# A change to a kernel

A Trainium2 kernel in raw Bass. Each change is traced through the code before it is run; then its result is given, and at the end why.

## The inputs

From the reference program:

~~~python
kernel_name = 'mk_perceiver_d2_seqx_r2_c9a521'
~~~

The reference program's inputs, by name, type and shape:

~~~text
x: float32 [8, 64, 512]
ctx_1024: float32 [8, 512, 512]
mask_BxS2_ik0: int32 [8, 512]
L0_xattn_ln_gamma: float32 [512]
L0_xattn_ln_beta: float32 [512]
L0_xattn_w_q: float32 [512, 1024]
L0_xattn_w_kv: float32 [512, 2048]
L0_xattn_w_out: float32 [1024, 512]
L0_xattn_b_out: float32 [512]
L0_xattn_gate: float32 [1]
L0_attn_Wq: float32 [512, 512]
L0_attn_Wk: float32 [512, 512]
L0_attn_Wv: float32 [512, 512]
L0_attn_Wo: float32 [512, 512]
L0_attn_W_gamma: float32 [16]
L0_attn_b_gamma: float32 [16]
L0_attn_W_lambda: float32 [16]
L0_attn_b_lambda: float32 [16]
L0_ffn_positions: int32 [512]
L0_ffn_theta: float32 [32]
L0_ffn_gamma1: float32 [512]
L0_ffn_gamma2: float32 [512]
L0_ffn_q_w: float32 [512, 1024]
L0_ffn_q_b: float32 [1024]
L0_ffn_k_w: float32 [512, 1024]
L0_ffn_k_b: float32 [1024]
L0_ffn_v_w: float32 [512, 1024]
L0_ffn_v_b: float32 [1024]
L0_ffn_o_w: float32 [1024, 512]
L0_ffn_o_b: float32 [512]
L0_ffn_router_w: float32 [512, 31]
L0_ffn_router_b: float32 [31]
L0_ffn_sh_w1: float32 [512, 512]
L0_ffn_sh_b1: float32 [512]
L0_ffn_sh_w2: float32 [512, 512]
L0_ffn_sh_b2: float32 [512]
L0_ffn_re_w1: float32 [31, 512, 512]
L0_ffn_re_b1: float32 [31, 512]
L0_ffn_re_w2: float32 [31, 512, 512]
L0_ffn_re_b2: float32 [31, 512]
L1_xattn_Wq: float32 [512, 512]
L1_xattn_bq: float32 [512]
L1_xattn_Wk: float32 [512, 512]
L1_xattn_bk: float32 [512]
L1_xattn_Wv: float32 [512, 512]
L1_xattn_bv: float32 [512]
L1_xattn_Wo: float32 [512, 512]
L1_xattn_bo: float32 [512]
L1_attn_Wq: float32 [512, 512]
L1_attn_Wk: float32 [512, 512]
L1_attn_Wv: float32 [512, 512]
L1_attn_Wo: float32 [512, 512]
L1_attn_Wig: float32 [512, 4]
L1_attn_big: float32 [4]
L1_attn_Wfg: float32 [512, 4]
L1_attn_bfg: float32 [4]
L1_attn_norm_w: float32 [4, 128]
L1_attn_Wdown: float32 [512, 512]
L1_ffn_gate_w: float32 [512, 16]
L1_ffn_gate_b: float32 [16]
L1_ffn_w1: float32 [16, 512, 704]
L1_ffn_b1: float32 [16, 704]
L1_ffn_w3: float32 [16, 512, 704]
L1_ffn_b3: float32 [16, 704]
L1_ffn_w2: float32 [16, 704, 512]
L1_ffn_b2: float32 [16, 512]
L1_ffn_sw1: float32 [512, 1408]
L1_ffn_sb1: float32 [1408]
L1_ffn_sw3: float32 [512, 1408]
L1_ffn_sb3: float32 [1408]
L1_ffn_sw2: float32 [1408, 512]
L1_ffn_sb2: float32 [512]
~~~

## The kernel

This version passes the check below. Parts that the changes do not touch are left out, as marked.

~~~python
from contextlib import ExitStack
import concourse.bass as bass
from concourse import mybir
import numpy as np
P = 128
F32 = mybir.dt.float32
F32R = mybir.dt.float32r
I32 = mybir.dt.int32
U32 = mybir.dt.uint32
ALU = mybir.AluOpType
ACT = mybir.ActivationFunctionType
AX_X = mybir.AxisListType.X
NSEQ, SEQ, DIM, CTX = 8, 64, 512, 512
TOK = NSEQ * SEQ
NT = TOK // P
KT = DIM // P
# ... lines 17 to 29 left out
NW = 8
# ... lines 31 to 48 left out
        self.sem, self.n = sem, 0
    def up(self, by=1):
        self.n += by
        return by
class Shared:
    def __init__(self, sem, total, base=0):
        self.sem, self.total, self.base = sem, total, base
    def at(self, n):
        return self.base + n
    def then(self, total):
        return Shared(self.sem, total, self.base + self.total)
def build_program(nc, A, out_dram):
# ... lines 61 to 63 left out
    def sem(name):
        return ctx.enter_context(nc.semaphore(name))
    x = sbuf("x_tok", [P, NT, DIM])
    xn = sbuf("xn_tok", [P, NT, DIM])
# ... lines 68 to 83 left out
    ARENA = 23424
    EXPERTS_END = ARENA - 4 * DIM - 3 * KT * CTX
    arena = sbuf("arena", [P, ARENA])
    banks = [ctx.enter_context(nc.psum_tensor(f"bank{i}", [P, 512], F32)) for i in range(8)]
# ... lines 88 to 102 left out
    def row(name, j=0, n=None):
        a, w = ROWS[name]
        return rows[:, a + j:a + j + (w if n is None else n)]
# ... lines 106 to 109 left out
    def blocks(ap, n):
        return ap.rearrange("p (a b) -> p a b", a=n)
# ... lines 112 to 128 left out
    vec, sca, gps = Tally(sem("vector_own")), Tally(sem("scalar_own")), Tally(sem("gpsimd_own"))
# ... lines 130 to 161 left out
    weights, _filled = {}, [0] * NW
    for _use, _slot, _name, _chunk in LOADS:
        _filled[_slot] += 16
        weights[_use] = Weight(_slot, _name, _chunk, _filled[_slot])
    def load_weight(sp, use):
        w = weights[use]
        sp.dma_start(wslot[w.slot], w.source).then_inc(w.landed, 16)
# ... lines 169 to 172 left out
    def project_tokens(pe, out, lhs, w, j0, n, k0=0, start=True, stop=True):
        for k in range(KT):
            s = pe.matmul(out, lhs(k0 + k), w[:, k, j0:j0 + n], start=(start and k == 0), stop=(stop and k == KT - 1))
        return s
# ... lines 177 to 210 left out
    root_asked, root_done = sem("root_asked"), sem("root_done")
    asked_v, taken_a = Tally(root_asked), Tally(root_asked)
    def root_scalar(act, ap):
        taken_a.up()
        act.wait_ge(root_asked, taken_a.n)
        act.activation(ap, ap, ACT.Sqrt).then_inc(root_done, 1)
    def stat(slot, i):
        return norm_small[:, slot, i, :]
    def layer_statistics(dve, src, slot, i):
        st = stat(slot, i)
        dve.bn_stats(st[:, 0:6], src[:, i, :]).then_inc(vec.sem, vec.up())
        dve.wait_ge(vec.sem, vec.n)
        dve.bn_aggr(st[:, 6:8], st[:, 0:6]).then_inc(vec.sem, vec.up())
        dve.wait_ge(vec.sem, vec.n)
        dve.tensor_scalar(st[:, 8:9], st[:, 7:8], EPS_LN, None, ALU.add).then_inc(root_asked, asked_v.up())
        return asked_v.n
    def layer_scale(dve, src, dst, slot, i, root):
        st = stat(slot, i)
        dve.wait_ge(root_done, root)
        dve.reciprocal(st[:, 8:9], st[:, 8:9]).then_inc(vec.sem, vec.up())
        dve.wait_ge(vec.sem, vec.n)
        return dve.tensor_scalar(dst[:, i, :], src[:, i, :], st[:, 6:7], st[:, 8:9], ALU.subtract, ALU.mult)
    def layer_norm_vector(dve, src, dst, slot, i):
# ... lines 234 to 251 stand in the diff
    out_turned, xnT_a = sem("out_turned"), sem("xnT_a")
    TURN, TURN_IN1 = (1, 2, 3, 5, 6), 4
    def turn_tile(pe, src, i):
# ... lines 255 to 275 stand in the diff
    def output_vector(dve, use, finish, normalise):
        for i in range(NT):
            output_tile_vector(dve, use, i, banks[i % 3], finish, normalise)
    def output_tile_vector(dve, use, i, bank, finish, normalise):
        dve.wait_ge(out_mm, NT * use + i + 1)
        finish(i, bank).then_inc(out_read, 1)
        dve.wait_ge(out_read, NT * use + i + 1)
        normalise(i).then_inc(out_normed, 1)
    def output_scalar(act, use, roots):
        for i in range(NT + 1):
            if i < NT:
                roots(i)
            if i:
                turned_scalar(act, TURN[use], i - 1)
    def turned_scalar(act, turn, i):
        act.wait_ge(out_turned, NT * (turn - 1) + i + 1)
        act.copy(xnT[:, :, i * P:(i + 1) * P], blocks(banks[4 + i][:, :], KT)).then_inc(xnT_a, 1)
    def wait_xnT(e, turn, i=NT - 1):
        e.wait_ge(xnT_a, NT * (turn - 1) + i + 1)
    def finish_plain(dve):
        return lambda i, bank: dve.tensor_tensor(x[:, i, :], bank[:, :], x[:, i, :], ALU.add)
    ctx_in = sem("ctx_in")
    class CrossAttention:
        def __init__(self, layer, head_dim, scale, masked, with_bias, ctx_base, before=None):
# ... lines 300 to 305 left out
            L = Layout(SPLIT_ARENA)
# ... lines 307 to 309 left out
            if layer == 1:
                assert L.at <= EXPERTS_END
                L = Layout(EXPERTS_END)
            self.ctxT = L(KT, CTX)
            self.kT, self.v = [L(KT, CTX), kT1], [L(CTX // P, DIM), v1]
            self.prob = [L(CTX) for _ in range(2)] if masked else [xn[:, i, :] for i in range(2)]
            self.keep = [L(CTX) for _ in range(2)] if masked else []
            self.probT = [blocks(xn[:, i, :], CTX // P) for i in range(2, 4)]
# ... lines 318 to 333 left out
            self.place = {p: i for i, p in enumerate(self.through)}
# ... lines 335 to 353 left out
            def shared(name, total):
                return before.shared[name].then(total) if before else Shared(sem("cross_" + name), total)
# ... lines 356 to 371 left out
        def wait_split_source(self, e, s):
# ... lines 373 to 376 left out
            else:
                w = weights[f"x{self.layer}_{s[1]}{s[2] if self.parts > 1 else ''}"]
                e.wait_ge(w.landed, w.value)
# ... lines 380 to 388 left out
        def split_scalar(self, act, s):
            high, _, src = self.split_tensors(s)
            self.wait_split_source(act, s)
            act.copy(high, src).then_inc(self.high.sem, 1)
        def split_vector(self, dve, s):
            high, low, src = self.split_tensors(s)
            dve.wait_ge(self.high.sem, self.high.at(self.split_no[s]))
            dve.tensor_tensor(low, src, high, ALU.subtract).then_inc(self.low.sem, 1)
# ... lines 397 to 421 left out
        def kv_out(self, e, c, g, bank):
            e.wait_ge(self.kv_mm.sem, self.kv_mm.at(2 * KT * c + g + 1))
            if g < KT:
                if c >= 2:
                    e.wait_ge(self.scored.sem, self.scored.at((c - 1) * self.quads))
# ... lines 427 to 430 left out
        def kv_scalar(self, act, c, g, bank=None):
# ... lines 432 to 434 left out
            dst = self.kv_out(act, c, g, bank)
            if g < KT and self.with_bias:
                act.wait_ge(cols_in, 16)
                act.activation(dst, bank[:, :], ACT.Identity, bias=col("bk", g)).then_inc(self.kv_a.sem, 1)
            else:
                act.copy(dst, bank[:, :]).then_inc(self.kv_a.sem, 1)
        def kv_vector(self, dve, c, g):
            if self.evac[c, g][0] != "v":
                return
            dst = self.kv_out(dve, c, g, self.kv_bank(c, g))
            dve.tensor_copy(dst, self.kv_bank(c, g)[:, :]).then_inc(self.kv_v.sem, 1)
        def queries_tensor(self, pe, tiles):
            for m in tiles:
                bank = self.bank_free(pe, self.place["q", m])
                w = weights[f"x{self.layer}_q{m // KT if self.parts > 1 else ''}"]
                pe.wait_ge(w.landed, w.value)
                project_into(pe, bank[:, :], w.view, (m % KT) * P, P, lambda k: xnT[:, k, :]).then_inc(self.q_mm.sem, 1)
# ... lines 452 to 459 left out
        def blocks_gpsimd(self, pool):
# ... lines 461 to 463 left out
            for n, (c, u) in enumerate(self.units):
                pool.wait_ge(self.q_a.sem, self.q_a.at(u + 1))
                if n >= 2:
                    pool.wait_ge(self.scored.sem, self.scored.at(n - 1))
# ... lines 468 to 474 left out
        def scores_tensor(self, pe, n):
# ... lines 476 to 481 left out
            half = P // 2
# ... lines 483 to 497 left out
            last.then_inc(self.scored.sem, 1)
        def softmax_vector(self, dve, n):
            c, u = self.units[n]
            dve.wait_ge(self.scored.sem, self.scored.at(n + 1))
            for s in range(2):
                k = 2 * n + s
                bank, st, pr = banks[3 + s], self.stat[:, k % 4, :], self.prob[s]
                if self.masked:
                    dve.wait_ge(self.mask_made, c + 1)
                    if n >= 1:
                        dve.wait_ge(self.turned.sem, self.turned.at(k - 1))
                    dve.tensor_tensor_reduce(out=pr, in0=bank[:, :], in1=self.keep[c % 2], scale=1.0, scalar=-3.0e38,
                                             op0=ALU.add, op1=ALU.max, accum_out=st[:, 0:1]).then_inc(vec.sem, vec.up())
                else:
                    dve.reduce_max(st[:, 0:1], bank[:, :], AX_X).then_inc(vec.sem, vec.up())
                dve.wait_ge(vec.sem, vec.n)
                dve.tensor_scalar(st[:, 1:2], st[:, 0:1], -self.scale, None, ALU.mult).then_inc(self.topped.sem, 1)
            for s in range(2):
                k = 2 * n + s
                st, pr = self.stat[:, k % 4, :], self.prob[s]
                dve.wait_ge(self.exped.sem, self.exped.at(k + 1))
                dve.reciprocal(st[:, 3:4], st[:, 2:3]).then_inc(vec.sem, vec.up())
                dve.wait_ge(vec.sem, vec.n)
                dve.tensor_scalar(pr, pr, st[:, 3:4], None, ALU.mult).then_inc(self.normed.sem, 1)
        def softmax_scalar(self, act, n):
            for s in range(2):
                k = 2 * n + s
                st, pr = self.stat[:, k % 4, :], self.prob[s]
                source = pr if self.masked else banks[3 + s][:, :]
                act.wait_ge(self.topped.sem, self.topped.at(k + 1))
                if n >= 1:
                    act.wait_ge(self.turned.sem, self.turned.at(k - 1))
                act.activation(pr, source, ACT.Exp, bias=st[:, 1:2], scale=self.scale,
                               accum_out=st[:, 2:3]).then_inc(self.exped.sem, 1)
        def turn_tensor(self, pe, n):
            for s in range(2):
# ... lines 534 to 539 left out
                last.then_inc(self.turned.sem, 1)
        def turn_scalar(self, act, n):
            for s in range(2):
                act.wait_ge(self.turned.sem, self.turned.at(2 * n + s + 1))
                if n >= 1:
                    act.wait_ge(self.valued.sem, self.valued.at(n))
                act.copy(self.probT[s], blocks(banks[5 + s][:, :], CTX // P)).then_inc(self.probT_a.sem, 1)
# ... lines 547 to 646 left out
    x0.stat = small_layout()(4, 8)
    x1.stat = small_layout()(4, 8)
# ... lines 649 to 671 left out
    def cross0_scalar(act):
# ... lines 673 to 685 left out
        act.activation(tanh_gate, row("gate"), ACT.Tanh).then_inc(gate_a, 1)
        output_scalar(act, 0, lambda i: layer_norm_scalar(act, 0, i))
    def cross0_vector(dve):
        for s in x0.split_order[0:3 * KT]:
            x0.split_vector(dve, s)
        roots = []
        for i in range(NT):
            dve.wait_ge(x_in[i], 16)
            roots.append(layer_statistics(dve, x, 0, i))
        for i in range(NT):
            layer_scale(dve, x, xn, 0, i, roots[i]).then_inc(vec.sem, vec.up())
        dve.wait_ge(vec.sem, vec.n)
        roots = [layer_statistics(dve, xn, 1, i) for i in range(NT)]
        for i in range(NT):
            layer_scale(dve, xn, xn, 1, i, roots[i]).then_inc(first_normed, 1)
# ... lines 701 to 708 left out
        def finish_gated(i, bank):
            dve.wait_ge(rows_in, 16)
            dve.tensor_tensor(xn[:, i, :], bank[:, :], row("b_out"), ALU.add).then_inc(vec.sem, vec.up())
            dve.wait_ge(vec.sem, vec.n)
            dve.wait_ge(gate_a, 1)
            return dve.scalar_tensor_tensor(out=x[:, i, :], in0=xn[:, i, :], scalar=tanh_gate, in1=x[:, i, :],
                                            op0=ALU.mult, op1=ALU.add)
        output_vector(dve, 0, finish_gated, lambda i: layer_norm_vector(dve, x, xn, 0, i))
    def cross0_tensor(pe):
# ... lines 718 to 720 left out
        for i in range(NT):
            pe.wait_ge(first_normed, i + 1)
            for k in range(KT):
                s = pe.transpose(banks[4 + k][:, i * P:(i + 1) * P], xn[:, i, k * P:(k + 1) * P], ident[:, :])
# ... lines 725 to 728 left out
        pe.wait_ge(x0.out_v.sem, x0.out_v.at(len(x0.units)))
        output_tensor(pe, 0, x0.qT, ["x0_o0", "x0_o1"], xn)
    LIN_UNITS = [(i, j) for i in range(NT) for j in range(4)]
# ... lines 732 to 738 stand in the diff
    L = Layout()
    lin_qT, lin_vT, k_tok, yT = L(KT, TOK), L(KT, TOK), L(NT, DIM), L(KT, TOK)
    ksq = L(NT, DIM)
    decay = [L(KT, P) for _ in range(4)]
    L(3 * SEQ)
    decay += [L(KT, P) for _ in range(4)]
# ... lines 745 to 755 left out
    def linear_tensor(pe):
        w = weights["lin_k"]
        pe.wait_ge(w.landed, w.value)
        for i in range(NT):
            if i == NT - 1:
                turn_last(pe, 0, xn)
            wait_xnT(pe, TURN[0], i)
            project_tokens(pe, banks[LIN_K[i]][:, :], lambda k, i=i: xnT[:, k, i * P:(i + 1) * P], w.view, 0,
                           DIM).then_inc(lin_mm.sem, 1)
        for g, name in ((1, "lin_q"), (2, "lin_v")):
            w = weights[name]
            pe.wait_ge(w.landed, w.value)
            for m in range(KT):
                if g == 2:
                    pe.wait_ge(lin_v.sem, lin_v.at(NT))
                project_into(pe, banks[(4 * g + m) % 8][:, :], w.view, m * P, P, lambda k: xnT[:, k, :]).then_inc(lin_mm.sem, 1)
        pe.wait_ge(lin_a.sem, lin_a.at(1))
# ... lines 773 to 783 stand in the diff
            s.then_inc(lin_scored.sem, 1)
        def outcome(i):
            pe.wait_ge(lin_decayed.sem, lin_decayed.at(4 * i + 4))
            if i == 0:
                pe.wait_ge(lin_pool.sem, lin_pool.at(2))
            if i >= 2:
                pe.wait_ge(lin_out, i - 1)
            for hm in range(KT):
                for j in range(4):
                    r, h = 32 * j, 4 * hm + j
                    s = pe.matmul(banks[6 + i % 2][r:r + 32, hm * P:(hm + 1) * P], k_tok[:, i, 32 * h:32 * h + 32],
                                  decay[(4 * i + j) % 8][:, hm, :], start=True, stop=True)
            s.then_inc(lin_valued.sem, 1)
        for t in range(LN):
            i, j = LIN_UNITS[t]
# ... lines 799 to 801 left out
            if t >= 2:
                pe.wait_ge(lin_logged, t - 1)
            for hm in range(KT):
                c = i * HEADS + 4 * hm + j
# ... lines 806 to 818 stand in the diff
            dve.tensor_copy(k_tok[:, i, :], banks[LIN_K[i]][:, :]).then_inc(lin_v.sem, 1)
        dve.wait_ge(lin_pool.sem, lin_pool.at(1))
        dve.tensor_reduce(lg["n2"], by_head(ksq), AX_X, ALU.add).then_inc(gate_v.sem, 1)
# ... lines 822 to 831 left out
        s3 = blocks(lg["sum"], NT)
        for z, w, b in (("zg", "W_gamma", "b_gamma"), ("zl", "W_lambda", "b_lambda")):
            d3 = blocks(lg[z], NT)
            dve.tensor_tensor(d3, s3, over_middle(row(w), NT), ALU.mult).then_inc(vec.sem, vec.up())
            dve.wait_ge(vec.sem, vec.n)
            dve.scalar_tensor_tensor(out=d3, in0=d3, scalar=1.0 / 32, in1=over_middle(row(b), NT), op0=ALU.mult,
# ... lines 838 to 847 left out
        dve.tensor_scalar(lg["one_rho"], lg["one_rho"], -1.0, 1.0, ALU.mult, ALU.add).then_inc(lin_v.sem, 1)
        dve.wait_ge(lin_cum, 1)
        dve.tensor_copy(lg["minus_L"], banks[4][:, 0:G]).then_inc(vec.sem, vec.up())
# ... lines 851 to 863 stand in the diff
                if t >= 8:
# ... lines 865 to 875 stand in the diff
        for m in range(KT):
            act.wait_ge(lin_mm.sem, lin_mm.at(NT + m + 1))
            act.copy(lin_qT[:, m, :], banks[4 + m][:, :]).then_inc(lin_a.sem, 1)
# ... lines 879 to 886 left out
        def outcome(i):
            act.wait_ge(lin_valued.sem, lin_valued.at(i + 1))
            act.copy(yT[:, :, i * P:(i + 1) * P], blocks(banks[6 + i % 2][:, :], KT)).then_inc(lin_out, 1)
# ... lines 890 to 896 stand in the diff
            layer_norm_scalar(act, 0, i)
            rms_norm_scalar(act, i)
        output_scalar(act, 1, roots)
    def linear_gpsimd(pool):
# ... lines 901 to 905 left out
        for t in range(LN):
            i, j = LIN_UNITS[t]
            if t >= 4:
                pool.wait_ge(lin_logged, t - 3)
            pool.tensor_tensor(less[t % 4], over_middle(mask_ji[:, :], KT), over_last(blocks(lg["minus_L"], NT)[:, i, j::4], P),
# ... lines 911 to 913 left out
    self_scored, self_topped, self_exped = lin_scored.then(NT), Shared(sem("topped"), LN), lin_exped.then(LN)
    self_masked, self_inverse, self_normed = Shared(sem("masked"), LN), Shared(sem("inverse"), LN), sem("self_normed")
    self_turned, self_prob = Shared(sem("turned"), LN), Shared(sem("prob"), LN)
    self_valued, self_out = lin_valued.then(LN // 2), Shared(sem("out"), LN // 2)
    L = Layout()
# ... lines 919 to 924 stand in the diff
    pos, turns = L(SEQ), L(SEQ)
    self_oT = L(8, TOK)
    S = small_layout()
# ... lines 928 to 934 stand in the diff
        for n, waits in (("q1", (x0.low.sem, x0.low.at(x0.weight_split("k", 1)))), ("q2", (x0.low.sem, x0.low.at(x0.weight_split("v", 1)))),
                         ("k1", (out_mm, NT)), ("k2", (out_mm, NT)),
                         ("v0", (lin_mm.sem, lin_mm.at(NT))), ("v1", (lin_mm.sem, lin_mm.at(NT + KT))), ("o0", (lin_mm.sem, lin_mm.at(NT + 2 * KT))),
# ... lines 938 to 944 stand in the diff
            i, half = divmod(g, 2)
            w = weights[f"self_v{half}"]
            pe.wait_ge(w.landed, w.value)
            if g == 2:
                pe.wait_ge(self_a.sem, self_a.at(2 + 8 + ROPE_BANK.index(VALUE_BANK[g]) + 1))
            elif g > 2:
                pe.wait_ge(self_a.sem, self_a.at(4 * KT + g))
            project_tokens(pe, banks[VALUE_BANK[g]][:, :], lambda k, i=i: xnT[:, k, i * P:(i + 1) * P], w.view, 0,
                           DIM).then_inc(self_mm.sem, 1)
        wait_xnT(pe, TURN[1], 0)
        for g in VALUES_FIRST:
            values(g)
        turn_last(pe, 1, xn)
        wait_xnT(pe, TURN[1])
        n = 0
        for wa, wb in (("self_q1", "self_q2"), ("self_k1", "self_k2")):
            for m in range(KT):
                for name in (wa, wb):
                    w = weights[name]
                    pe.wait_ge(w.landed, w.value)
                    if n >= 6:
                        pe.wait_ge(self_a.sem, self_a.at(n - 5))
                    project_into(pe, banks[ROPE_BANK[n % 8]][:, :], w.view, m * P, P,
                                 lambda k: xnT[:, k, :]).then_inc(self_mm.sem, 1)
                    n += 1
        for g in VALUES_THEN:
            values(g)
        def scores(i):
            if i == 0:
                pe.wait_ge(rope_v, 8 * 2)
            else:
                pe.wait_ge(self_masked.sem, self_masked.at(4 * i))
            for hm in range(KT):
                for half, (qq, kk) in enumerate(((q1, k1), (q2, k2))):
                    for j in range(4):
                        r = 32 * j
                        s = pe.matmul(banks[j][:, hm * P:(hm + 1) * P], qq[r:r + 32, hm, i * P:(i + 1) * P],
                                      kk[r:r + 32, hm, i * P:(i + 1) * P], start=(half == 0), stop=(half == 1))
            s.then_inc(self_scored.sem, 1)
# ... lines 984 to 990 left out
        def outcome(pair):
            i = pair // 2
            if pair % 2 == 0:
                pe.wait_ge(self_a.sem, self_a.at(4 * KT + 2 * (i + 1)))
            if pair >= 1:
                pe.wait_ge(self_out.sem, self_out.at(pair))
            pe.wait_ge(self_prob.sem, self_prob.at(2 * pair + 2))
            for hm in range(KT):
                for half in range(2):
                    h, m = 4 * hm + 2 * (pair % 2) + half, 2 * pair + half
# ... lines 1001 to 1006 stand in the diff
            if t in VALUES_AT:
                values(VALUES_AT[t])
            if 2 <= t < LN + 2:
# ... lines 1010 to 1017 stand in the diff
        C1 = float(np.float32(6.28125))
        C2 = float(np.frombuffer((np.frombuffer(np.float32(2 * np.pi - C1).tobytes(), np.uint32)
                                  & np.uint32(0xFFFFF000)).tobytes(), np.float32)[0])
# ... lines 1021 to 1026 left out
        for dst, shift in ((sin, 0.0), (cos, PI / 2)):
# ... lines 1028 to 1033 left out
            src = ang
            for c in (C1, C2, C3):
                dve.wait_ge(vec.sem, vec.n)
                dve.scalar_tensor_tensor(out=dst, in0=turns, scalar=-c, in1=src, op0=ALU.mult,
                                         op1=ALU.add).then_inc(vec.sem, vec.up())
                src = dst
            dve.wait_ge(vec.sem, vec.n)
            if shift:
                dve.tensor_scalar(dst, dst, shift, None, ALU.add).then_inc(vec.sem, vec.up())
                dve.wait_ge(vec.sem, vec.n)
            dve.tensor_scalar(dst, dst, PI, -PI, ALU.min, ALU.max).then_inc(rope_angle, 1)
        ta = rope_tmp[0]
        for n in range(2 * KT):
            m, (o1, o2) = n % KT, ((q1, q2), (k1, k2))[n // KT]
            dve.wait_ge(self_a.sem, self_a.at(2 + 2 * n + 2))
            dve.wait_ge(rope_sin, 2)
            dve.tensor_tensor(by_seq(o1[:, m, :]), by_seq(ta), rope_cos, ALU.mult)
            dve.tensor_tensor(by_seq(o2[:, m, :]), by_seq(ta), rope_sn, ALU.mult).then_inc(vec.sem, vec.up())
            dve.wait_ge(vec.sem, vec.n)
            dve.wait_ge(rope_p.sem, rope_p.at(2 * n + 1))
# ... lines 1054 to 1060 stand in the diff
                if t >= 4:
                    dve.wait_ge(self_turned.sem, self_turned.at(t - 3))
                dve.tensor_tensor(pr, blocks(banks[t % 4][:, :], KT), over_middle(mask_ij[:, :], KT),
                                  ALU.add).then_inc(self_masked.sem, 1)
                dve.wait_ge(self_masked.sem, self_masked.at(t + 1))
                dve.tensor_reduce(self_mx[:, u, :], pr, AX_X, ALU.max).then_inc(vec.sem, vec.up())
                dve.wait_ge(vec.sem, vec.n)
                dve.tensor_scalar(self_mx[:, u, :], self_mx[:, u, :], -SELF_SCALE, None, ALU.mult).then_inc(self_topped.sem, 1)
            if 1 <= t <= LN:
# ... lines 1070 to 1087 stand in the diff
            act.activation(ap, ap, ACT.Sin).then_inc(rope_sin, 1)
        def values(g):
            i, half = divmod(g, 2)
            act.wait_ge(self_mm.sem, self_mm.at(g + 1 if g < 2 else 4 * KT + g + 1))
            act.copy(v_tok[:, i, half * DIM:(half + 1) * DIM], banks[VALUE_BANK[g]][:, :]).then_inc(self_a.sem, 1)
        for g in VALUES_FIRST:
            values(g)
        ta, tb = rope_tmp[0:2]
        for n in range(2 * KT):
# ... lines 1097 to 1100 left out
            act.wait_ge(cols_in, 16)
            act.activation(ta, banks[ROPE_BANK[(2 * n) % 8]][:, :], ACT.Identity, bias=col(ba, m)).then_inc(self_a.sem, 1)
            act.wait_ge(self_mm.sem, self_mm.at(2 + 2 * n + 2))
# ... lines 1104 to 1110 stand in the diff
                for hm in range(KT):
                    s = act.activation(pr[:, hm, :], pr[:, hm, :], ACT.Exp, bias=self_mx[:, u, hm:hm + 1],
                                       scale=SELF_SCALE, accum_out=self_sm[:, u, hm:hm + 1])
# ... lines 1114 to 1126 stand in the diff
        for n in range(2 * KT):
            pool.wait_ge(self_a.sem, self_a.at(2 + 2 * n + 2))
            pool.wait_ge(rope_sin, 2)
# ... lines 1130 to 1133 left out
        for m in range(LN):
# ... lines 1135 to 1138 left out
    moe_sems = {n: sem("moe_" + n) for n in (
        "routed", "shifted", "exped", "gates", "ranked", "slots", "counted", "over", "turned", "gatesT", "bias_mm",
# ... lines 1141 to 1145 left out
    class Experts:
        def __init__(self, layer, n, chosen, hidden_tiles, last_first, L, S, before=None):
# ... lines 1148 to 1162 left out
            self.gather = [arena[:, ARENA - (i + 1) * DIM:ARENA - i * DIM] for i in range(4)]
            self.totals = {"routed": 1, "shifted": 1, "exped": 1, "gates": 1, "ranked": 1, "slots": 2, "counted": 1,
                           "over": 1, "turned": 1, "gatesT": 1, "bias_mm": NT, "bias_v": NT,
# ... lines 1166 to 1170 left out
            self.s = {k: Shared(moe_sems[k], self.totals[k], base[k]) for k in self.totals}
# ... lines 1172 to 1184 left out
        def route_tile(self, pe, i, name, bank):
            w, n = weights[name], self.n
            pe.wait_ge(w.landed, w.value)
            return project_tokens(pe, bank[:, i * n:(i + 1) * n], lambda k: xnT[:, k, i * P:(i + 1) * P], w.view, 0, n)
# ... lines 1189 to 1227 left out
        def place_tensor(self, pe, rank_bank, count_bank, turn_bank):
# ... lines 1229 to 1241 left out
            s.then_inc(self.raised("turned"), 1)
# ... lines 1243 to 1274 left out
        def place_scalar(self, act, turn_bank):
            self.wait(act, "turned", 1)
# ... lines 1277 to 1338 left out
        def rows_vector(self, dve, ex):
# ... lines 1340 to 1342 left out
            dve.tensor_copy(self.tokT[ex % 2], blocks(banks[ex % 2][:, :], KT)).then_inc(self.raised("tok_v"), 1)
        def down_tensor(self, pe, ex, w2):
            if ex >= 2:
                self.wait(pe, "out_a", ex - 1)
            pe.wait_ge(w2.landed, w2.value)
# ... lines 1348 to 1368 left out
        def combine_gpsimd(self, pool):
            self.wait(pool, "slots", 2)
            self.wait_stored(pool)
            for j in range(NT * self.chosen):
                i, k = divmod(j, self.chosen)
                buf, landed, _ = self.back_buffer(j)
# ... lines 1375 to 1378 left out
                pool.indirect_dma_start(
                    out=buf, out_offset=None, in_=expert_out[self.layer],
                    in_offset=bass.IndirectOffsetOnAxis(ap=self.first_at[:, i, k:k + 1], axis=0)).then_inc(landed, 16)
        def combine_vector(self, dve, i):
            for k in range(self.chosen):
                j = i * self.chosen + k
                buf, landed, value = self.back_buffer(j)
                dve.wait_ge(landed, value)
# ... lines 1387 to 1489 left out
        def rest_vector(self, dve, activate=None):
            r = self.r
            self.rest_begin(dve)
            for ex in range(self.n):
                for c in range(3):
# ... lines 1495 to 1497 left out
                    dve.tensor_copy(self.tokT_long[:, :, c * P:(c + 1) * P],
                                    blocks(banks[0][:, :], KT)).then_inc(r["v"], 1)
# ... lines 1500 to 1535 left out
    sh_mm, sh_a = Shared(sem("sh_mm"), KT + NT), Shared(sem("sh_a"), KT)
    sh_v, sh_pool = Shared(sem("sh_v"), NT), Shared(sem("sh_pool"), NT)
    x1_normed = sem("in1_normed")
    L = Layout()
# ... lines 1540 to 1549 left out
    def plain_tensor(pe, g):
        m, bank = g % KT, banks[g % KT]
        if g < KT:
            project_into(pe, bank[:, :], weights["x1_k"].view, m * P, P, lambda k: x1.ctxT[:, k, :]).then_inc(x1.kv_mm.sem, 1)
# ... lines 1554 to 1556 left out
    def experts0_sync(sp):
        for name, waits in (("sh_w1", (self_mm.sem, self_mm.at(17))), ("sh_w2", (self_mm.sem, self_mm.at(18))), ("router", (self_mm.sem, self_mm.at(23))),
                            ("e0_w1", (self_mm.sem, self_mm.at(24))), ("e0_w2", (out_mm, 3 * NT)), ("x1_k", (self_mm.sem, self_mm.at(9))),
# ... lines 1560 to 1562 left out
        sp.wait_ge(out_mm, 3 * NT)
        x1.load_context(sp, 0)
        sp.wait_ge(out_normed, 3 * NT)
        sp.dma_start(token_rows.rearrange("(i p) d -> p i d", p=P), an[:, :, :]).then_inc(moe0.raised("rows_out"), 16)
        sp.dma_start(moe0.b2[0:E0, :], A["L0_ffn_re_b2"]).then_inc(b2_in, 16)
        moe0.list_sync(sp)
        def load_rest(e, ex, landed):
            for j in (1, 2):
                e.dma_start(wslot[j - 1], A[f"L0_ffn_re_w{j}"][ex]).then_inc(landed, 16)
        def rest(e):
            moe0.rest_sync(e, load_rest)
            e.wait_ge(moe0.r["mm"], moe0.down_mm(E0 - 1, 2))
            for name in ("x1_k", "x1_v"):
                e.dma_start(wslot[weights[name].slot], weights[name].source).then_inc(moe0.r["w_in"], 16)
        for ex in range(1, E0):
# ... lines 1578 to 1581 left out
            if ex == 1:
                sp.wait_ge(out_mm, 3 * NT)
# ... lines 1584 to 1597 left out
    def experts0_tensor(pe):
        w1 = weights["sh_w1"]
        def half_tile(m, half):
            pe.wait_ge(w1.landed, w1.value)
            c = half * TOK // 2
            return project_into(pe, banks[m][:, c:c + TOK // 2], w1.view, m * P, P, lambda k: xnT[:, k, c:c + TOK // 2])
        for i in range(NT - 1):
            wait_xnT(pe, TURN[2], i)
# ... lines 1606 to 1609 left out
        wait_xnT(pe, TURN[2])
# ... lines 1611 to 1613 left out
        for m in SH_ORDER[2:]:
            project_into(pe, banks[m][:, :], w1.view, m * P, P, lambda k: xnT[:, k, :]).then_inc(sh_mm.sem, 1)
        pe.wait_ge(weights["x1_k"].landed, weights["x1_k"].value)
# ... lines 1617 to 1622 left out
        pe.wait_ge(w.landed, w.value)
# ... lines 1624 to 1630 left out
        pe.wait_ge(weights["x1_v"].landed, weights["x1_v"].value)
# ... lines 1632 to 1639 left out
        for ex in range(E0):
            w1 = weights[f"e{ex}_w1"]
            pe.wait_ge(w1.landed, w1.value)
# ... lines 1643 to 1659 left out
    def experts0_vector(dve):
# ... lines 1661 to 1684 left out
        for i in range(NT):
            moe0.combine_vector(dve, i)
            layer_norm_vector(dve, x, xn, 0, i).then_inc(x1_normed, 1)
    def gelu0(act, ex, m, h, bank):
        return act.activation(h, bank, ACT.Gelu, bias=col("re_b1", HT0 * ex + m))
# ... lines 1690 to 1731 left out
    def experts0_gpsimd(pool):
        for i in range(NT):
            pool.wait_ge(out_normed, 2 * NT + i + 1)
            pool.tensor_tensor(xn[:, i, :], xn[:, i, :], an[:, i, :], ALU.add).then_inc(gps.sem, gps.up())
            pool.wait_ge(gps.sem, gps.n)
            pool.tensor_tensor(x[:, i, :], xn[:, i, :], x[:, i, :], ALU.add).then_inc(gps.sem, gps.up())
            pool.wait_ge(gps.sem, gps.n)
            pool.tensor_tensor(x[:, i, :], x[:, i, :], row("sh_b2"), ALU.add).then_inc(sh_pool.sem, 1)
# ... lines 1740 to 1757 left out
    def cross1_vector(dve):
        x1.attend_vector(dve)
        def finish_bias(i, bank):
            dve.tensor_tensor(xn[:, i, :], bank[:, :], row("bo"), ALU.add).then_inc(vec.sem, vec.up())
# ... lines 1762 to 1775 left out
    ls_exped, ls_floor, ls_weighted, ls_inverse = self_exped.then(NT), sem("ls_floor"), lin_decayed.then(NT), self_inverse.then(NT)
# ... lines 1777 to 1779 left out
    NH, SOFT_CAP = 4, 15.0
    L = Layout()
# ... lines 1782 to 1796 left out
    def lstm_tensor(pe):
        def gates(i):
            w = weights["lstm_ifg"]
            pe.wait_ge(w.landed, w.value)
            wait_xnT(pe, TURN[3], i)
# ... lines 1802 to 1805 left out
        pe.wait_ge(w.landed, w.value)
        project_tokens(pe, banks[1][:, :], lambda k: xnT[:, k, 0:P], w.view, 0, DIM).then_inc(ls_mm.sem, 1)
# ... lines 1808 to 1810 left out
        pe.wait_ge(w.landed, w.value)
        for m in range(KT):
            project_into(pe, banks[LS_Q[m]][:, :], w.view, m * P, P, lambda k: xnT[:, k, :]).then_inc(ls_mm.sem, 1)
# ... lines 1814 to 1817 left out
        pe.wait_ge(w.landed, w.value)
        for m in range(KT):
            if m >= 2:
                pe.wait_ge(ls_a.sem, ls_a.at(m - 1))
            project_into(pe, banks[LS_K[m]][:, :], w.view, m * P, P, lambda k: xnT[:, k, :]).then_inc(ls_mm.sem, 1)
        def project_tile(name, i, at):
            w = weights[name]
            pe.wait_ge(w.landed, w.value)
# ... lines 1826 to 1884 left out
    def lstm_vector(dve):
        dve.wait_ge(ls_mm.sem, ls_mm.at(2))
        dve.wait_ge(rows_in, 16)
        dve.tensor_tensor(ifg, blocks(banks[3][:, 0:8 * NT], NT), over_middle(row("b_ifg"), NT), ALU.add).then_inc(ls_gate_v.sem, 1)
# ... lines 1889 to 1897 left out
        roots = {}
        def centre(i):
            st = head_rstd[:, i * NH:(i + 1) * NH]
            dve.wait_ge(root_done, roots[i])
            dve.reciprocal(st, st).then_inc(vec.sem, vec.up())
# ... lines 1903 to 1907 left out
        for t in range(NT + 2):
# ... lines 1909 to 1928 left out
            if t < NT:
                i = t
                dve.wait_ge(ls_spread.sem, ls_spread.at(i + 1))
                dve.tensor_tensor(ls_D[i % 2], blocks(banks[i % 2][:, :], NH), mask_h, ALU.add).then_inc(ls_masked.sem, 1)
# ... lines 1933 to 1940 left out
            if 2 <= t:
# ... lines 1942 to 1956 left out
                dve.tensor_scalar(head_rstd[:, i * NH:(i + 1) * NH], head_mv[:, i * NH:(i + 1) * NH, 1], 1e-6, None,
                                  ALU.add).then_inc(root_asked, asked_v.up())
# ... lines 1959 to 1963 left out
    def lstm_scalar(act):
# ... lines 1965 to 1985 left out
        for t in range(NT + 2):
# ... lines 1987 to 1998 left out
            if 1 <= t <= NT:
# ... lines 2000 to 2005 left out
                act.copy(ls_CTb[n % 2], blocks(banks[2][:, :], NH)).then_inc(ls_CT.sem, 1)
# ... lines 2007 to 2009 left out
        for i in range(NT + 1):
            if i < NT:
                act.wait_ge(ls_hT_mm, i + 1)
                act.copy(ls_hT[:, :, i * P:(i + 1) * P], blocks(banks[2 + i % 2][:, :], KT)).then_inc(ls_hT_a, 1)
# ... lines 2014 to 2018 left out
    def lstm_gpsimd(pool):
        pool.wait_ge(rows_in, 16)
        def scale(i):
            pool.wait_ge(ls_a.sem, ls_a.at(1 + 2 * KT + OUTPUT_AT[i] + 1))
            pool.tensor_tensor(ls_o[:, i, :], ls_o[:, i, :], row("norm_w"), ALU.mult).then_inc(ls_scaled, 1)
# ... lines 2024 to 2031 left out
    L = Layout()
# ... lines 2033 to 2058 left out
    def dma_expert(sp, slot, kind, ex, landed):
        buf = slots1[slot]
        if kind == 2:
            full = (HT1 - 1) * DIM
            sp.dma_start(buf[:, 0:full], A["L1_w2_full"][ex]).then_inc(landed, 16)
            sp.dma_start(buf[:, full:full + DIM], A["L1_w2_last"][ex]).then_inc(landed, 16)
        else:
            sp.dma_start(buf[:, 0:KT * INTER1], A["L1_w1" if kind == 0 else "L1_w3"][ex]).then_inc(landed, 16)
    def load_expert(sp, n):
        dma_expert(sp, n % 8, n % 3, n // 3, expert_in[n % 8])
    def experts1_sync(sp):
        sp.wait_ge(x1.q_mm.sem, x1.q_mm.at(x1.tiles))
        load_weight(sp, "gate")
        for name, waits in (("s0_w1", (out_mm, 4 * NT)), ("s0_w3", (ls_mm.sem, ls_mm.at(6))), ("s0_w2", (ls_mm.sem, ls_mm.at(11))),
# ... lines 2073 to 2078 left out
        sp.wait_ge(out_normed, 5 * NT)
        sp.dma_start(token_rows.rearrange("(i p) d -> p i d", p=P), xn[:, :, :]).then_inc(moe1.raised("rows_out"), 16)
        for name, waits in (("s2_w1", (out_mm, 5 * NT)), ("s2_w3", (moe1.raised("routed"), moe1.s["routed"].at(1))),
# ... lines 2082 to 2098 left out
    def shared_down_tensor(pe, g):
        w2 = weights[f"s{g}_w2"]
        pe.wait_ge(w2.landed, w2.value)
# ... lines 2102 to 2116 left out
    def experts1_tensor(pe):
        first = (weights["s0_w1"], weights["s0_w3"])
        def half_tile(j, half):
            w, c = first[j], half * TOK // 2
            pe.wait_ge(w.landed, w.value)
            return project_into(pe, banks[sh1_bank(0) + j][:, c:c + TOK // 2], w.view, 0, P, lambda k: xnT[:, k, c:c + TOK // 2])
        for i in range(NT - 1):
            wait_xnT(pe, TURN[4], i)
# ... lines 2125 to 2128 left out
        wait_xnT(pe, TURN[4])
# ... lines 2130 to 2132 left out
        for g, tiles in enumerate(GROUPS):
            w1, w3 = weights[f"s{g}_w1"], weights[f"s{g}_w3"]
            pe.wait_ge(w1.landed, w1.value)
            pe.wait_ge(w3.landed, w3.value)
            for t in tiles:
# ... lines 2138 to 2141 left out
                project_into(pe, banks[sh1_bank(t)][:, :], w1.view, (t % 4) * P, P, lambda k: xnT[:, k, :]).then_inc(sh1_mm.sem, 1)
                if t >= 2:
                    pe.wait_ge(sh1_v.sem, sh1_v.at(t - 1))
                project_into(pe, banks[sh1_bank(t) + 1][:, :], w3.view, (t % 4) * P, P, lambda k: xnT[:, k, :]).then_inc(sh1_mm.sem, 1)
# ... lines 2146 to 2415 left out
~~~

## The check

Each version is built for the chip and then run in the instruction-level simulator with its race detector on. The run must end, and the outputs must be finite and agree with the reference within bounds. A version can fail by a data race, a semaphore race, a deadlock, NaN or inf, wrong values, a read of memory that it has not written, or a refusal by the build. The simulator fills memory that was never written with NaN and refuses most reads of bytes that still belong to an earlier tile. The race detector takes semaphore waits and drains, with what follows from them, as order. Queue order serves between TensorE's matmuls and transposes, except in the row-tile case below; on another engine it does not order a compute instruction's write after an earlier compute instruction's read, whatever the distance. It also counts as data races, when nothing orders them, two engines on one PSUM bank and 32-partition quadrant, reads included; two matmuls from different row tiles of one tiling mode into one bank and quadrant; and two Pool instructions in which different Q7 cores both read or both write the same 16 partitions, the cores being counted from each operand's start partition. A wait on an engine's compute instruction covers its earlier compute instructions. Most reads of SBUF or PSUM bytes last written under another tensor's name are refused, padding included.

## Change 1, to the kernel above

~~~diff
--- before.py
+++ after.py
@@ -234,18 +234,23 @@
         return layer_scale(dve, src, dst, slot, i, layer_statistics(dve, src, slot, i))
     def layer_norm_scalar(act, slot, i):
         root_scalar(act, stat(slot, i)[:, 8:9])
-    def rms_norm_vector(dve, src, dst, gamma, i):
+    def rms_statistics(dve, src, i):
         st = stat(1, i)
         dve.tensor_tensor_reduce(out=square[:, :], in0=src[:, i, :], in1=src[:, i, :], scale=1.0 / DIM, scalar=0.0,
                                  op0=ALU.mult, op1=ALU.add, accum_out=st[:, 0:1]).then_inc(vec.sem, vec.up())
         dve.wait_ge(vec.sem, vec.n)
         dve.tensor_scalar(st[:, 1:2], st[:, 0:1], EPS_LN, None, ALU.add).then_inc(root_asked, asked_v.up())
-        dve.wait_ge(root_done, asked_v.n)
+        return asked_v.n
+    def rms_scale(dve, src, dst, gamma, i, root):
+        st = stat(1, i)
+        dve.wait_ge(root_done, root)
         dve.reciprocal(st[:, 1:2], st[:, 1:2]).then_inc(vec.sem, vec.up())
         dve.wait_ge(vec.sem, vec.n)
         dve.wait_ge(rows_in, 16)
         return dve.scalar_tensor_tensor(out=dst[:, i, :], in0=src[:, i, :], scalar=st[:, 1:2], in1=gamma,
                                         op0=ALU.mult, op1=ALU.mult)
+    def rms_norm_vector(dve, src, dst, gamma, i):
+        return rms_scale(dve, src, dst, gamma, i, rms_statistics(dve, src, i))
     def rms_norm_scalar(act, i):
         root_scalar(act, stat(1, i)[:, 1:2])
     out_mm, out_read, out_normed = sem("out_mm"), sem("out_read"), sem("out_normed")
@@ -255,21 +260,27 @@
         for k in range(KT):
             s = pe.transpose(banks[4 + i][:, k * P:(k + 1) * P], src[:, i, k * P:(k + 1) * P], ident[:, :])
         s.then_inc(out_turned, 1)
+    def output_tile(pe, srcT, names, i, bank):
+        for n, name in enumerate(names):
+            w = weights[name]
+            pe.wait_ge(w.landed, w.value)
+            s = project_tokens(pe, bank[:, :], lambda k: srcT[:, k, i * P:(i + 1) * P], w.view, 0, DIM, k0=n * KT,
+                               start=(n == 0), stop=(n == len(names) - 1))
+        s.then_inc(out_mm, 1)
+    def output_order(pe, use, project, src):
+        for i in range(NT):
+            project(i)
+            if i > 0:
+                pe.wait_ge(out_normed, NT * use + i)
+                turn_tile(pe, src, i - 1)
     def output_tensor(pe, use, srcT, names, src, make=None, n_banks=3):
-        for name in names:
-            pe.wait_ge(weights[name].landed, weights[name].value)
-        for i in range(NT):
+        def project(i):
             if make:
                 make(i)
             if i >= n_banks:
                 pe.wait_ge(out_read, NT * use + i - n_banks + 1)
-            for n, name in enumerate(names):
-                s = project_tokens(pe, banks[i % n_banks][:, :], lambda k, i=i: srcT[:, k, i * P:(i + 1) * P],
-                                   weights[name].view, 0, DIM, k0=n * KT, start=(n == 0), stop=(n == len(names) - 1))
-            s.then_inc(out_mm, 1)
-            if i > 0:
-                pe.wait_ge(out_normed, NT * use + i)
-                turn_tile(pe, src, i - 1)
+            output_tile(pe, srcT, names, i, banks[i % n_banks])
+        output_order(pe, use, project, src)
     def turn_last(pe, use, src):
         pe.wait_ge(out_normed, NT * use + NT)
         turn_tile(pe, src, NT - 1)
@@ -732,7 +743,7 @@
     LN = len(LIN_UNITS)
     lin_mm, lin_a, lin_v = Shared(sem("mm"), NT + 2 * KT), Shared(sem("a"), 2 * KT), Shared(sem("v"), NT + 1)
     lin_pool, lin_cum = Shared(sem("pool"), 2 + LN), sem("lin_cum")
-    lin_spread, lin_scored = Shared(sem("spread"), LN), Shared(sem("scored"), NT)
+    lin_spread, lin_scored = Shared(sem("spread"), LN), Shared(sem("scored"), 2 * NT)
     lin_logged, lin_exped, lin_decayed = sem("lin_logged"), Shared(sem("exped"), LN), Shared(sem("weighted"), LN)
     lin_valued, lin_out = Shared(sem("valued"), NT), sem("lin_out")
     gate_v, gate_s = Shared(sem("gate_v"), 5), Shared(sem("gate_s"), 4)
@@ -773,11 +784,11 @@
         pe.wait_ge(gate_s.sem, gate_s.at(4))
         pe.wait_ge(tables, UPTO)
         pe.matmul(banks[4][:, 0:G], upto[:, :], lg["log"][:, :], start=True, stop=True).then_inc(lin_cum, 1)
-        def scores(i):
+        def scores(i, part):
             if i:
-                pe.wait_ge(lin_decayed.sem, lin_decayed.at(4 * i))
+                pe.wait_ge(lin_decayed.sem, lin_decayed.at(4 * i - 2 + 2 * part))
             for hm in range(KT):
-                for j in range(4):
+                for j in (2 * part, 2 * part + 1):
                     r = 32 * j
                     s = pe.matmul(banks[j][:, hm * P:(hm + 1) * P], lin_vT[r:r + 32, hm, i * P:(i + 1) * P],
                                   lin_qT[r:r + 32, hm, i * P:(i + 1) * P], start=True, stop=True)
@@ -806,13 +817,22 @@
                 s = pe.matmul(banks[4 + t % 2][:, hm * P:(hm + 1) * P], lg["L"][:, c:c + 1].to_broadcast([P, P]),
                               ident[:, :], start=True, stop=True)
             s.then_inc(lin_spread.sem, 1)
-            if j == 0:
-                scores(i)
-                if i:
-                    outcome(i - 1)
-        outcome(NT - 1)
-        pe.wait_ge(lin_out, NT)
-        output_tensor(pe, 1, yT, ["lin_o"], xn)
+            if t == 0:
+                scores(0, 0)
+                scores(0, 1)
+            elif j == 3 and i + 1 < NT:
+                scores(i + 1, 0)
+            elif j == 1 and i:
+                scores(i, 1)
+                outcome(i - 1)
+        def projected(i):
+            if i < 2:
+                pe.wait_ge(lin_logged, LN - 1 + i)
+            elif i == 2:
+                outcome(NT - 1)
+            pe.wait_ge(lin_out, i + 1)
+            output_tile(pe, yT, ["lin_o"], i, banks[4 + i])
+        output_order(pe, 1, projected, xn)
     def linear_vector(dve):
         for i in range(NT):
             dve.wait_ge(lin_mm.sem, lin_mm.at(i + 1))
@@ -851,13 +871,6 @@
         dve.wait_ge(vec.sem, vec.n)
         dve.tensor_scalar(lg["L"], lg["minus_L"], -1.0, None, ALU.mult).then_inc(gate_v.sem, 1)
         for t in range(LN + 1):
-            if t >= 1:
-                n = t - 1
-                dve.wait_ge(lin_exped.sem, lin_exped.at(n + 1))
-                i, j = LIN_UNITS[n]
-                dve.wait_ge(lin_scored.sem, lin_scored.at(i + 1))
-                dve.tensor_tensor(decay[n % 8], blocks(banks[j][:, :], KT), decay[n % 8],
-                                  ALU.mult).then_inc(lin_decayed.sem, 1)
             if t < LN:
                 dve.wait_ge(lin_spread.sem, lin_spread.at(t + 1))
                 dve.wait_ge(lin_pool.sem, lin_pool.at(2 + t + 1))
@@ -865,11 +878,19 @@
                     dve.wait_ge(lin_valued.sem, lin_valued.at((t - 8) // 4 + 1))
                 dve.tensor_tensor(decay[t % 8], blocks(banks[4 + t % 2][:, :], KT), less[t % 4],
                                   ALU.add).then_inc(lin_logged, 1)
+            if t >= 1:
+                n = t - 1
+                i, j = LIN_UNITS[n]
+                dve.wait_ge(lin_exped.sem, lin_exped.at(n + 1))
+                dve.wait_ge(lin_scored.sem, lin_scored.at(2 * i + j // 2 + 1))
+                dve.tensor_tensor(decay[n % 8], blocks(banks[j][:, :], KT), decay[n % 8],
+                                  ALU.mult).then_inc(lin_decayed.sem, 1)
         def normalise(i):
             layer_norm_vector(dve, x, xn, 0, i).then_inc(vec.sem, vec.up())
             dve.wait_ge(vec.sem, vec.n)
             return rms_norm_vector(dve, xn, xn, row("gamma1"), i)
-        output_vector(dve, 1, finish_plain(dve), normalise)
+        for i in range(NT):
+            output_tile_vector(dve, 1, i, banks[4 + i], finish_plain(dve), normalise)
     def linear_scalar(act):
         act.wait_ge(gate_v.sem, gate_v.at(1))
         act.activation(lg["rn"], lg["n2"], ACT.Sqrt).then_inc(gate_s.sem, 1)
@@ -890,7 +911,7 @@
         for t in range(LN):
             act.wait_ge(lin_logged, t + 1)
             act.activation(decay[t % 8], decay[t % 8], ACT.Exp).then_inc(lin_exped.sem, 1)
-            if t % 4 == 1 and t > 4:
+            if t % 4 == 2 and t > 4:
                 outcome(t // 4 - 1)
         outcome(NT - 1)
         def roots(i):
@@ -919,6 +940,7 @@
     q1, q2, k1, k2 = (L(KT, TOK) for _ in range(4))
     v_tok = L(NT, 2 * DIM)
     cos, sin, ang = L(SEQ), L(SEQ), L(SEQ)
+    ROPE_AT = L.at
     rope_tmp = [L(DIM) for _ in range(4)]
     soft = [L(KT, P) for _ in range(4)]
     self_probT = [L(KT, P) for _ in range(4)]
@@ -928,7 +950,7 @@
     self_mx, self_sm = S(4, 4), S(4, 4)
     SELF_SCALE = 64 ** -0.5
     rope_cos, rope_sn = over_middle(cos, NSEQ), over_middle(sin, NSEQ)
-    an = q1
+    an = arena[:, ROPE_AT:ROPE_AT + NT * DIM].rearrange("p (i d) -> p i d", i=NT)
     def by_seq(ap):
         return ap.rearrange("p (b s) -> p b s", b=NSEQ)
     def selfattn_sync(sp):
@@ -938,7 +960,8 @@
                          ("o1", (out_mm, 2 * NT))):
             sp.wait_ge(*waits)
             load_weight(sp, f"self_{n}")
-    VALUES_FIRST, VALUES_THEN, VALUES_AT = (0, 1), (2,), {1: 3, 3: 4, 5: 5, 7: 6, 9: 7}
+    VALUES_FIRST, VALUES_THEN, VALUES_AT = (0, 1), (2,), {0: 3, 1: 4, 3: 5, 5: 6, 7: 7}
+    PROJECT_AT = 8
     VALUE_BANK, ROPE_BANK = (3, 1, 7, 7, 7, 7, 7, 7), (0, 2, 4, 5, 6, 7, 3, 1)
     def selfattn_tensor(pe):
         def values(g):
@@ -1001,6 +1024,22 @@
                     s = pe.matmul(banks[6][64 * half:64 * half + 64, hm * P:(hm + 1) * P], v_tok[:, i, 64 * h:64 * h + 64],
                                   self_probT[m % 4][:, hm, :], start=True, stop=True)
             s.then_inc(self_valued.sem, 1)
+        def project(i, half):
+            if half == 0:
+                pe.wait_ge(self_out.sem, self_out.at(2 * i + 2))
+                if i == 0:
+                    pe.wait_ge(self_a.sem, self_a.at(4 * KT + 8))
+                else:
+                    pe.wait_ge(out_read, NT * 2 + i)
+            w = weights[f"self_o{half}"]
+            pe.wait_ge(w.landed, w.value)
+            s = project_tokens(pe, banks[7][:, :], lambda k: self_oT[:, k, i * P:(i + 1) * P], w.view, 0, DIM, k0=half * KT,
+                               start=(half == 0), stop=(half == 1))
+            if half:
+                s.then_inc(out_mm, 1)
+        def turned(i):
+            pe.wait_ge(out_normed, NT * 2 + i + 1)
+            turn_tile(pe, an, i)
         for t in range(LN + 3):
             if t < LN and t % 4 == 0:
                 scores(t // 4)
@@ -1010,8 +1049,14 @@
                 turn(t - 2)
             if t >= 4 and t % 2 == 0:
                 outcome(t // 2 - 2)
-        pe.wait_ge(self_out.sem, self_out.at(LN // 2))
-        output_tensor(pe, 2, self_oT, ["self_o0", "self_o1"], an)
+            if t >= PROJECT_AT and t % 4 < 2:
+                project(t // 4 - 2, t % 4)
+        pe.wait_ge(self_prob.sem, self_prob.at(LN))
+        for i in range(2):
+            turned(i)
+        for half in range(2):
+            project(NT - 1, half)
+        turned(2)
     def selfattn_vector(dve):
         PI = float(np.pi)
         ROUND = 1.5 * 2.0 ** 23
@@ -1054,7 +1099,19 @@
             dve.tensor_tensor(o1[:, m, :], o1[:, m, :], rope_tmp[2], ALU.subtract).then_inc(rope_v, 1)
             dve.wait_ge(rope_p.sem, rope_p.at(2 * n + 2))
             dve.tensor_tensor(o2[:, m, :], o2[:, m, :], rope_tmp[3], ALU.add).then_inc(rope_v, 1)
-        for t in range(LN + 3):
+        def finish_attention(i, bank):
+            dve.tensor_tensor(xn[:, i, :], bank[:, :], xn[:, i, :], ALU.add).then_inc(vec.sem, vec.up())
+            dve.wait_ge(vec.sem, vec.n)
+            return dve.tensor_tensor(xn[:, i, :], xn[:, i, :], row("o_b"), ALU.add)
+        def finish(i):
+            dve.wait_ge(out_mm, NT * 2 + i + 1)
+            finish_attention(i, banks[7]).then_inc(out_read, 1)
+            dve.wait_ge(out_read, NT * 2 + i + 1)
+            roots[i] = rms_statistics(dve, xn, i)
+        def normalise(i):
+            rms_scale(dve, xn, an, row("gamma2"), i, roots[i]).then_inc(out_normed, 1)
+        roots = {}
+        for t in range(LN + 4):
             if t < LN:
                 u, pr = t % 4, soft[t % 4]
                 dve.wait_ge(self_scored.sem, self_scored.at(t // 4 + 1))
@@ -1070,18 +1127,19 @@
                 m = (t - 1) % 4
                 dve.wait_ge(self_exped.sem, self_exped.at(t))
                 dve.reciprocal(self_sm[:, m, :], self_sm[:, m, :]).then_inc(self_inverse.sem, 1)
-            if t >= 4 and t % 2 == 0:
+            if 4 <= t < LN + 3 and t % 2 == 0:
                 pair = t // 2 - 2
                 i, f = pair // 2, pair % 2
                 vb = cols[:, COLS["v_b"][0] + f:COLS["v_b"][0] + 8:2]
                 dve.wait_ge(self_valued.sem, self_valued.at(pair + 1))
                 dve.tensor_tensor(self_oT[:, f::2, i * P:(i + 1) * P], blocks(banks[6][:, :], KT), over_last(vb, P),
                                   ALU.add).then_inc(self_out.sem, 1)
-        def finish_attention(i, bank):
-            dve.tensor_tensor(xn[:, i, :], bank[:, :], xn[:, i, :], ALU.add).then_inc(vec.sem, vec.up())
-            dve.wait_ge(vec.sem, vec.n)
-            return dve.tensor_tensor(xn[:, i, :], xn[:, i, :], row("o_b"), ALU.add)
-        output_vector(dve, 2, finish_attention, lambda i: rms_norm_vector(dve, xn, an, row("gamma2"), i))
+            if t >= PROJECT_AT + 2 and t % 4 == 2:
+                finish(t // 4 - 2)
+            if t >= PROJECT_AT + 2 and t % 4 == 3:
+                normalise(t // 4 - 2)
+        finish(NT - 1)
+        normalise(NT - 1)
     def selfattn_scalar(act):
         for n, ap in enumerate((sin, cos)):
             act.wait_ge(rope_angle, 2 + n)
@@ -1104,7 +1162,7 @@
             act.activation(tb, banks[ROPE_BANK[(2 * n + 1) % 8]][:, :], ACT.Identity, bias=col(bb, m)).then_inc(self_a.sem, 1)
         for g in VALUES_THEN:
             values(g)
-        for t in range(LN + 2):
+        for t in range(LN + 4):
             if t < LN:
                 u, pr = t % 4, soft[t % 4]
                 act.wait_ge(self_topped.sem, self_topped.at(t + 1))
@@ -1114,13 +1172,17 @@
                 s.then_inc(self_exped.sem, 1)
             if t in VALUES_AT:
                 values(VALUES_AT[t])
-            if 2 <= t:
+            if 2 <= t < LN + 2:
                 m = t - 2
                 act.wait_ge(self_turned.sem, self_turned.at(m + 1))
                 if m >= 4:
                     act.wait_ge(self_valued.sem, self_valued.at(m // 2 - 1))
                 act.copy(self_probT[m % 4], blocks(banks[4 + m % 2][:, :], KT)).then_inc(self_prob.sem, 1)
-        output_scalar(act, 2, lambda i: rms_norm_scalar(act, i))
+            if t >= PROJECT_AT + 2 and t % 4 == 2:
+                rms_norm_scalar(act, t // 4 - 2)
+        rms_norm_scalar(act, NT - 1)
+        for i in range(NT):
+            turned_scalar(act, TURN[2], i)
     def selfattn_gpsimd(pool):
         pool.iota(ang.bitcast(I32), pattern=[[1, SEQ]], base=0, channel_multiplier=0).then_inc(rope_angle, 1)
         tb, tc, td = rope_tmp[1:4]
~~~

### Trace

1. Hunks in order.
- RMS norm is split into `rms_statistics` and `rms_scale` (`stat(1, i)`, `root_asked`, `root_done`).
- `output_tile` and `output_order` are factored out of `output_tensor`.
- `lin_scored` total goes from NT to 2*NT.
- Linear `scores(i, part)` covers banks 0-1 or 2-3, with wait `4*i-2+2*part` on `lin_decayed`.
- The linear unit loop moves scores and outcomes. The output projection uses banks 4+i through `projected`, and `outcome(NT-1)` moves inside `projected(2)`.
- VectorE forms the logged value of t before the decayed value of t-1. Its output reads `banks[4 + i]`.
- ScalarE moves its linear outcomes to t%4 == 2.
- `an` moves from `q1` onto `rope_tmp`.
- Self-attention value slots move, and the projections enter the loop on bank 7, with matching VectorE and ScalarE changes.

2. RMS split. `rms_norm_vector` calls statistics and then scale with `asked_v.n`, so its instructions stay in the earlier order. `output_tensor` still takes the banks `i % n_banks`; its weight waits only move into each tile. Both close.

3. Score counts. PE t=0 gives `lin_scored` 1 and 2; t=3 gives 3 (`scores(1,0)`); t=5 gives 4; t=7 gives 5; t=9 gives 6; t=11 gives 7; t=13 gives 8. VectorE asks `2*i + j//2 + 1`: n=0 asks 1, n=6 (i=1, j=2) asks 4, n=15 asks 8. Producer and consumer agree. `lin_scored.then(NT)` starts the self counts at 8 past the base, which matches the new total.

4. Are banks 0-3 overwritten too early? `scores(1,0)` waits decayed 2, so units 0 and 1 have read banks 0 and 1. `scores(1,1)` waits 4, covering banks 2 and 3. For i=3 the waits are 10 and 12, which are units up to 9 and up to 11. Bank j receives only row tile 32j from these matmuls. No collision arises here.

5. Can the unit loop stall? At PE t=3, decayed 2 comes from VectorE t=2, which needs spread 3, issued at PE t=2. At PE t=5, decayed 4 comes from VectorE t=4, which needs spread 5, issued at PE t=4. VectorE t=8 waits valued 1, given by PE `outcome(0)` at t=5; t=12 waits valued 2, given at PE t=9. PE `outcome(2)` at t=13 waits `lin_out` 1, and ScalarE gives it at t=6 after valued 1. ScalarE t=14 waits valued 3, which PE gives at t=13. The loop runs through.

6. Decay slots: logged t writes `decay[t % 8]` while decayed t-1 uses the neighbouring slot. Reuse at t=8 through 11 has valued 1, the read of slots 0-3. This order closes.

7. Projection banks. `projected(0)` waits `lin_logged` 15: unit 14, the last reader of bank 4, is done. `projected(1)` waits 16, covering unit 15 in bank 5. `projected(2)` takes bank 6 after `lin_out` 3, when ScalarE has copied outcome 2. `projected(3)` takes bank 7 after `lin_out` 4. The turn of tile i-1 re-enters bank 4+i-1 only after that tile's `out_normed`, which follows its read. The banks are guarded.

8. Can the PE reach `outcome(3)`? The loop calls `outcome(i - 1)` at j == 1 with i = 1, 2, 3, so it covers outcomes 0, 1 and 2. The old `outcome(NT - 1)` before the output is removed, and the only remaining call is `elif i == 2: outcome(NT - 1)` inside `projected`. `output_order` runs `project(0)`, then `project(1)`, then at i=1 executes `pe.wait_ge(out_normed, NT * use + i)`, the value 5. Only after that come the turn of tile 0 and `project(2)`. PE thus needs tile 0 of this output normalised before it issues outcome 3.

9. Who raises `out_normed` to 5? Use 0 brings it to 4. The fifth comes from VectorE `output_tile_vector(dve, 1, 0, ...)`, through `normalise(0)`. This calls `layer_norm_vector`, whose `layer_scale` executes `dve.wait_ge(root_done, root)`. The root is ScalarE's work: `root_scalar` is the incrementer, reached for this tile through `roots(0)` in `output_scalar(act, 1, roots)`.

10. Is ScalarE free to serve that root? After its t loop the code runs `outcome(NT - 1)` and only then `output_scalar(act, 1, roots)`. Its in-loop outcomes at t = 6, 10, 14 are 0, 1 and 2. The final one executes `act.wait_ge(lin_valued.sem, lin_valued.at(i + 1))` with i=3, so value 4. That fourth increment is the PE's `outcome(3)`, the call of step 8.

11. The cycle is PE waits `out_normed` 5; VectorE waits the first `root_done` of this output; ScalarE waits `lin_valued` 4; PE would issue the increment only past its own wait. Could an older count satisfy one of them? `asked_v.n` grows by one per request and `root_done` by one per service, so the new request is unmet. `lin_valued` has exactly 3 increments by then. The Trainium skill's overview page gives each engine its own instruction stream, synchronised through semaphores; an instruction behind an engine's blocked wait is not reached. GpSimd raises neither of these counts in the printed code, and a later section's increment sits behind the same stopped streams. The old order issued `outcome(NT-1)` before any output tile, so it had no such cycle.

12. Remaining places. `an` covers 4*512 = 2048 elements, exactly the four `rope_tmp` tiles of 512, so it does not run into `soft`. Its first write, `rms_scale` for tile 0, comes at VectorE t=11, long after the rope arithmetic. The self projection order differs from the linear one: `turned(0)` comes after the loop and after `self_prob` reaches its full count, while ScalarE serves tile 0's root at t=10. That section does not repeat the cycle, and execution would not reach it anyway.

13. Forecast: steps 3 to 7 show ordered accesses up to the linear output, so no race is found ahead of the stop. The three-engine cycle of step 11 has no timing dependence and is met on every schedule. The kernel should hang at the second tile of the linear output.

Verdict before the run: it deadlocks (chance of passing: 2 in 100).

### Result

The version deadlocked.

~~~text
DeadlockException: Deadlock detected!
simulate(): machine quiescent with 31 timeline(s) still parked — deadlock:
  core 0 I-126: parked on SemWait { wait: SyncWait { sync_type: semaphore, id: 120, ant_name: Some("out_mm"), wait_mode: sem_ge_imm, wait_value: Some(8), wait_reg: None }, receive_overhead_ns: 0 }
  core 0 I-13851: parked on SemWait { wait: SyncWait { sync_type: semaphore, id: 119, ant_name: Some("root_done"), wait_mode: sem_ge_imm, wait_value: Some(13), wait_reg: None }, receive_overhead_ns: 7 }
  core 0 I-17960: parked on SemWait { wait: SyncWait { sync_type: semaphore, id: 163, ant_name: Some("valued"), wait_mode: sem_ge_imm, wait_value: Some(4), wait_reg: None }, receive_overhead_ns: 8 }
[cut]
~~~

## Trying a fix

Step 11 found it. `root_done` 13 is the first root of output 1, and `valued` 4 is `outcome(NT - 1)`, held behind `out_normed` 5; `out_mm` 8 starves too. Issuing it in `projected(1)` precedes that wait and keeps project 0 ahead. The message is cut.

~~~diff
--- before.py
+++ after.py
@@ -829,5 +829,5 @@
             if i < 2:
                 pe.wait_ge(lin_logged, LN - 1 + i)
-            elif i == 2:
+            if i == 1:
                 outcome(NT - 1)
             pe.wait_ge(lin_out, i + 1)
~~~

Outcome 3 needs decayed 16 and `lin_out` 2, neither behind the output. It fills bank 7, which tile 3 takes only after `lin_out` 4, so ScalarE reaches the roots and the cycle opens. The self-attention loop's counts close on recount. The main risk is hidden: the moved `an` now lies where left-out expert buffers or `square` might overlap it, and the first stop kept that from being tested. Chance of passing: 77 in 100.

The patched version passed the check.

The run confirms that the cycle is gone and that the change's self-attention part, which the first run never reached, passes with it; it was not run on a chip. The patch cures the fault and adds no wait. It gives up one overlap: `project(1)` now stands behind `outcome(NT - 1)` and its wait for `lin_decayed` 16. The forecast's worry about `an` and `square` was a guess at left-out lines, and no failure came of it.

## Why change 1 failed

The rule that decides the case is that an increment behind an engine's own wait cannot come before that wait passes, so a wait that needs that increment, even through other engines, never passes. It follows from the order of the code and from the Trainium skill's overview, where each engine runs its own stream, synchronised by semaphores. Before the change, `outcome(NT - 1)` and `pe.wait_ge(lin_out, NT)` stood before `output_tensor`. A chip would hang too (not run).

The trace in hindsight. The forecast was right. Steps 8 to 11 decided it, and they hold. The printed part of the message shows the waits for `root_done` 13 and `valued` 4; the PE's wait for `out_normed` 5 is read from the code. The result settles the forecast of step 5 that the unit loop runs through, since ScalarE reached its last outcome. It also agrees with step 13 that no race is reported ahead of the stop. The self-attention part in step 12 was not reached by the failing run; the patched version passed with it unchanged.

To carry over. When a producing call is moved to a later place in its engine's stream, as here into a pipelined output loop, list the waits now ahead of it and follow each through the other engines, checking whether one of them must first receive that call's own increment.
